# Selective state-space layer and routed expert feed-forward over 32 sequences

A Trainium2 kernel in raw Bass, and a series of changes to it. Each change is traced through the code, then its result is given.

The kernel runs 32 sequences through a software pipeline in which step `k` works on different stages of sequences `k - 3` to `k + 3` and loads `k + 4`. Each engine has its own in-order program: the tensor engine does all matmuls, the vector engine does scans, gating and routing, the scalar engine does table functions and PSUM copies, Pool builds `inject` and most read products, and the sync engine issues DMAs. All eight PSUM banks are taken by `decay_ps`, three work `banks` and `acc_ps`, so the smaller `_ps` names are views that share them in turn. Counting semaphores order reuse, and a wait names the number of increments that the sequence and group require. FFN gate and up weights are staged once and split into high and low parts, whose products are summed in three matmuls.

## The inputs

The reference program's inputs, by name, type and shape:

~~~text
L0_attn_x: float32 [32, 256, 128]
L0_attn_W_in: float32 [512, 128]
L0_attn_conv_w: float32 [256, 1, 4]
L0_attn_conv_b: float32 [256]
L0_attn_W_gate: float32 [96, 256]
L0_attn_W_delta: float32 [256, 64]
L0_attn_delta_bias: float32 [256]
L0_attn_A_log: float32 [256, 16]
L0_attn_D: float32 [256]
L0_attn_W_out: float32 [128, 256]
L0_ffn_gate_w: float32 [8, 128]
L0_ffn_w_gate: float32 [8, 128, 176]
L0_ffn_w_up: float32 [8, 128, 176]
L0_ffn_w_down: float32 [8, 176, 128]
L0_ffn_sw_gate: float32 [128, 352]
L0_ffn_sw_up: float32 [128, 352]
L0_ffn_sw_down: float32 [352, 128]
~~~

## The kernel

This version passes the check below. Parts that the changes do not touch are left out, as marked.

~~~python
import math
from contextlib import ExitStack
import concourse.bass as bass
from concourse import mybir
ALU = mybir.AluOpType
ACT = mybir.ActivationFunctionType
AX = mybir.AxisListType
F32 = mybir.dt.float32
F32R = mybir.dt.float32r
P = 128
SEQS, T, DIM = 32, 256, 128
HIDDEN, STATES, RANK, TAPS = 256, 16, 64, 4
HALVES = HIDDEN // P
TILES = T // P
GS = 4
CB = P // GS
JB = P // CB
SG = STATES // GS
GROUPS = HALVES * SG
GATES = RANK + 2 * STATES
EXPERTS, WIDTH, SHARED = 8, 176, 352
ROUTED = EXPERTS * WIDTH
FEATURES = ROUTED + SHARED
RCHUNKS = ROUTED // P
CHUNKS = -(-FEATURES // P)
LAST = FEATURES - (CHUNKS - 1) * P
NSH = CHUNKS - RCHUNKS
PADDED = CHUNKS * P
PAIRS = CHUNKS // 2
COMBS = 1 + (RCHUNKS - 1) // 2
PARTS = 2
STAGED, LOADED = 2, 5
FIRST, LAST_STEP = -3, SEQS + 2
PRODUCTS = ((0, 0), (1, 0), (0, 1))
EPS = 1e-5
SCALE = 2.5
LOW = 32
FILL = 6
RX, RU, RI, RS, RR, RP = 5, 3, 4, 3, 3, 3
OWN = (0, 4)
OTHERS = GROUPS - len(OWN)
GATE_BANK = [0, 2, 1, 0, 0, 0, 0]
UP_BANK = [1, 0, 2, 1, 1, 2, 1]
COMB_BANK = [0, 1, 0, 1, 0, 1]
def rows(chunk):
    return LAST if chunk == NSH - 1 else P
def others(n, q):
    return OTHERS * n + q - sum(o < q for o in OWN)
def of_others(at):
    n, i = divmod(at, OTHERS)
    return GROUPS * n + [q for q in range(GROUPS) if q not in OWN][i]
def own(n, q):
    return len(OWN) * n + OWN.index(q)
def owned_before(at):
    n, q = divmod(at, GROUPS)
    return len(OWN) * n + sum(o < q for o in OWN)
def comb_chunks(i):
    return [NSH] if i == 0 else [NSH - 1 + 2 * i, NSH + 2 * i]
def build(nc, x, W_in, conv_w, conv_b, W_gate, W_delta, delta_bias, A_log, Dskip, W_out,
          gate_w, w_gate, w_up, w_down, sw_gate, sw_up, sw_down, out):
    with ExitStack() as ctx:
        def sb(name, shape, dt=F32):
            return ctx.enter_context(nc.sbuf_tensor(name, shape, dt))
        def sem(name):
            return ctx.enter_context(nc.semaphore(name))
# ... lines 66 to 85 left out
        eps = sb("eps", [P, 1])
        wconv = [sb(f"wconv{i}", [DIM, HALVES, TAPS, P], F32R) for i in range(PARTS)]
        wo = [sb(f"wo{i}", [DIM, HALVES, P], F32R) for i in range(PARTS)]
        wg = sb("wg", [P, HALVES, GATES])
        wdelta = sb("wdelta", [GATES + 1, HALVES, P])
        wout = sb("wout", [P, HALVES, DIM])
        router = sb("router", [DIM, EXPERTS])
        router_parts = [sb(f"router_part{i}", [DIM, EXPERTS], F32R) for i in range(PARTS)]
        ffn_gate = [sb(f"ffn_gate{i}", [DIM, PADDED], F32R) for i in range(PARTS)]
        ffn_up = [sb(f"ffn_up{i}", [DIM, PADDED], F32R) for i in range(PARTS)]
        ffn_down = sb("ffn_down", [P, CHUNKS, DIM])
        ident = sb("ident", [P, P])
# ... lines 98 to 108 left out
        xn = sb("xn", [P, TILES, DIM])
        xnT_parts = [sb(f"xnT_part{i}", [DIM, TAPS - 1 + T], F32R) for i in range(PARTS)]
        u = [sb(f"u{i}", [P, HALVES, T]) for i in range(RU)]
        gate = [sb(f"gate{i}", [P, HALVES, T]) for i in range(2)]
# ... lines 113 to 121 left out
        xn2 = sb("xn2", [P, TILES, DIM])
        xn2T_parts = [[sb(f"xn2T{b}_part{i}", [DIM, T], F32R) for i in range(PARTS)] for b in range(2)]
        top = sb("top", [P, TILES])
        shifted = sb("shifted", [P, TILES, FILL + EXPERTS])
# ... lines 126 to 135 left out
        decay_ps = ctx.enter_context(nc.psum_tensor("decay_ps", [P, 2, JB, T], F32))
        banks = [ctx.enter_context(nc.psum_tensor(f"work{i}_ps", [P, 512], F32)) for i in range(3)]
        acc_ps = ctx.enter_context(nc.psum_tensor("acc_ps", [P, 512], F32))
# ... lines 139 to 153 left out
        bc_dram = nc.dram_tensor("bc_rows", (GS, 2, SG, T), F32).ap()
# ... lines 155 to 160 left out
        ffn_high = sem("ffn_high")
        ffn_ready = sem("ffn_ready")
        prep = sem("prep")
        prep_a = sem("prep_a")
# ... lines 165 to 187 left out
        gate_mm = sem("gate_mm")
        gate_done = sem("gate_done")
        g_mm = sem("g_mm")
        g_done = sem("g_done")
# ... lines 192 to 207 left out
        proj_mm = sem("proj_mm")
        x1_done = sem("x1_done")
        xn2T_mm = sem("xn2T_mm")
        xn2T_high = sem("xn2T_high")
# ... lines 212 to 219 left out
        comb_steps = sem("comb_steps")
        comb_split = sem("comb_split")
        combT_mm = sem("combT_mm")
        combT_done = sem("combT_done")
        ffg_mm = sem("ffg_mm")
        ffu_mm = sem("ffu_mm")
        silu_done = sem("silu_done")
        h_done = sem("h_done")
        cb_mm = sem("cb_mm")
        hc_done = sem("hc_done")
# ... lines 230 to 259 left out
        def count(value):
            return max(value, 0)
        def steps(body):
            for k in range(FIRST, LAST_STEP + 1):
                body(k, lambda lag: 0 <= k + lag < SEQS, lambda lag: 1 <= k + lag < SEQS)
# ... lines 265 to 267 left out
        ACT_WEIGHTS = 4 * HALVES
        EARLY_WEIGHTS = 4
        WEIGHTS = EARLY_WEIGHTS + 1 + HALVES + 1 + HALVES
        block = ctx.enter_context(nc.Block())
        @block.sync
        def _(sp):
# ... lines 274 to 280 left out
            def load_x(n):
                sp.wait_ge(x1_done, count(n - RX + 1))
                sp.dma_start(x_in[n % RX][:], x_t[n]).then_inc(x_loaded[n % RX], 16)
            def store(n):
                sp.wait_ge(result_done, n + 1)
                sp.dma_start(out_t[n], result[n % 2][:]).then_inc(stored[n % 2], 16)
            def rows_out(n):
                sp.wait_ge(g_done, n + 1)
                sp.wait_ge(b_in, 16 * n)
                sp.wait_ge(c_in, 16 * n)
                sp.dma_start(bc_dram.rearrange("s w g t -> (w g) s t"), g_sb[RANK:GATES, :]).then_inc(bc_out, 16)
            def spread_rows(n, which, landed):
                rows_of = bc_dram[:, which, :, :].rearrange("s g t -> s (g t)")
                sp.dma_start(bc[n % 2][:, which, :, :].rearrange("p g t -> p (g t)"),
                             rows_of.unsqueeze(0).broadcast_to([CB, GS, SG * T])).then_inc(landed, 16)
# ... lines 296 to 309 left out
            def spread_delta(n):
                sp.wait_ge(dd_done, n + 1)
                sp.wait_ge(du_done, n + 1)
                for half in range(HALVES):
                    spread_half(n, half)
# ... lines 315 to 324 left out
            for n in range(3, RX):
                load_x(n)
            def body(k, on, later):
                if on(-3):
                    store(k - 3)
                if k + 4 < SEQS and k + 4 >= LOADED:
                    load_x(k + 4)
                if later(1):
                    spread_delta(k + 1)
                if later(2):
                    rows_out(k + 2)
                if later(2):
                    spread_bc(k + 2)
            steps(body)
# ... lines 339 to 341 left out
        def _(pool):
# ... lines 343 to 354 left out
            def inject_group(n, q, many=1):
                half, g = divmod(q, SG)
                at = GROUPS * n + q
                if g == 0:
                    pool.wait_ge(rep_in[half], 16 * JB * (n + 1))
                    if half == 0:
                        pool.wait_ge(b_in, 16 * (n + 1))
                if n == 0 and q == STAGED:
                    pool.wait_ge(ffn_ready, PARTS)
                pool.wait_ge(state_done, count(at + many - RI))
                slot = at % RI
# ... lines 366 to 382 left out
            def shifts(m):
                pool.wait_ge(ln_rstd, m + 5)
                pool.tensor_tensor(shift[:], neg_mean[:], rstd[:], ALU.mult).then_inc(ln_shift, 1)
            def body(k, on, later):
                if on(0):
                    inject_group(k, 1)
                    inject_group(k, 2)
                    inject_group(k, 3)
                    read_group(k, 1)
                    inject_group(k, 4)
                    read_group(k, 2)
                    read_group(k, 3)
                    inject_group(k, 5)
                    inject_group(k, 6)
                    inject_group(k, 7)
                if later(3) or on(-1):
                    shifts(k - 1)
                if on(1):
                    inject_group(k + 1, 0)
                if on(0):
                    read_group(k, 5)
                    read_group(k, 6)
                    read_group(k, 7)
# ... lines 406 to 421 left out
        def _(act):
# ... lines 423 to 433 left out
            def silu(n, p):
                at = PAIRS * n + p
                act.wait_ge(ffg_mm, at + 1)
                act.wait_ge(h_done, count(at - 1))
                act.activation(g_silu[p % 2][:], banks[GATE_BANK[p]][:], ACT.Silu).then_inc(silu_done, 1)
            def decays(n, q):
                half, g = divmod(q, SG)
                at = GROUPS * n + q
                if g == 0:
                    act.wait_ge(rep_in[half], 16 * JB * (n + 1))
                if (q - 2) % GROUPS in OWN:
                    act.wait_ge(decay_zero, owned_before(at - 1) + 1)
                else:
                    act.wait_ge(state_done, count(at - 1))
                for j in range(JB):
                    col = (g * HALVES + half) * JB + j
                    last = act.activation(decay_ps[:, at % 2, j, 1:T], rep[(HALVES * n + half) % RP][:, j, 0, 1:T], ACT.Exp,
                                          scale=neg_a[:, col:col + 1])
                last.then_inc(decay_done, 1)
# ... lines 453 to 460 left out
            def rstds(m):
                act.wait_ge(ln_small, 2 * (m + 5))
                act.activation(rstd[:], log_var[:], ACT.Exp, scale=-0.5).then_inc(ln_rstd, 1)
# ... lines 464 to 478 left out
            def xn_high(n):
                act.wait_ge(xnT_mm, n + 1)
                act.wait_ge(gate_mm, n)
                act.copy(xnT_parts[0][:, TAPS - 1:], xnT_ps).then_inc(xnT_high, 1)
            def xn_low(n):
                act.wait_ge(xnT_rest, n + 1)
                act.copy(xnT_parts[1][:, TAPS - 1:], xnT_ps).then_inc(xnT_low, 1)
            def xn2_high(n):
                act.wait_ge(xn2T_mm, n + 1)
                act.wait_ge(ffu_mm, count(PAIRS * (n - 1)))
                act.copy(xn2T_parts[n % 2][0][:], xn2T_ps).then_inc(xn2T_high, 1)
            def xn2_low(n):
                act.wait_ge(xn2T_rest, n + 1)
                act.copy(xn2T_parts[n % 2][1][:], xn2T_ps).then_inc(xn2T_low, 1)
# ... lines 493 to 499 left out
            def gate_silu(n):
                act.wait_ge(gate_mm, n + 1)
                act.wait_ge(y_taken, count(HALVES * (n - 1)))
                act.activation(gate[n % 2][:].rearrange("p c t -> p (c t)"), gate_ps[:],
                               ACT.Silu).then_inc(gate_done, 1)
            def copy_g(n):
                act.wait_ge(g_mm, n + 1)
                act.wait_ge(bc_out, 16 * n)
                act.wait_ge(z_mm, n)
                act.copy(g_sb[0:GATES, :], g_ps).then_inc(g_done, 1)
            def copy_z(n):
                act.wait_ge(delta_done, n)
                act.wait_ge(z_mm, n + 1)
                act.copy(z_sb[:], z_ps).then_inc(z_copied, 1)
            def softplus(n):
                act.wait_ge(z_copied, n + 1)
                act.activation(delta_ps, z_sb[:], ACT.Softplus).then_inc(delta_done, 1)
            def copy_delta(n):
                act.wait_ge(du_done, n + 1)
                for half in range(HALVES):
                    act.wait_ge(rep_in[half], 16 * JB * n)
                act.copy(dd[:, :, 0, :], delta_ps).then_inc(dd_done, 1)
            def router_exps(n):
                act.wait_ge(shifted_done, n + 1)
                act.activation(expd[:], shifted[:, :, FILL:], ACT.Exp).then_inc(expd_done, 1)
                act.wait_ge(comb_steps, 4 * n)
                act.activation(scores[:, :, 1, :], shifted[:, :, FILL:], ACT.Exp, bias=small[:, 0:1]).then_inc(expd_done, 1)
            def copy_combT(n):
                act.wait_ge(combT_mm, n + 1)
                act.wait_ge(cb_mm, COMBS * n)
                act.copy(combT[:], combT_ps).then_inc(combT_done, 1)
            def body(k, on, later):
                if on(-2) or on(1):
                    act.preload_act_table_set("silu_and_others")
                if on(-2):
                    silu(k - 2, 0)
                    silu(k - 2, 1)
                if later(2):
                    norm1(k + 2)
                if on(-2):
                    silu(k - 2, 2)
                    silu(k - 2, 3)
                if on(1):
                    gate_silu(k + 1)
                if on(-2) or on(0):
                    act.preload_act_table_set("natural_log_exp_and_others")
                if on(-2):
                    router_exps(k - 2)
                if on(0):
                    decays(k, 2)
                if later(2):
                    xn_high(k + 2)
                if on(0):
                    decays(k, 3)
                if on(-2):
                    copy_combT(k - 2)
                if later(2):
                    xn_low(k + 2)
                if on(0):
                    decays(k, 4)
                if later(1):
                    act.preload_act_table_set("softplus")
                if on(-2):
                    act.wait_ge(combT_done, k - 1)
                if on(-2) and not on(-2):
                    act.wait_ge(comb_split, 2 * (k - 2) + 2)
                if later(1):
                    softplus(k + 1)
                if on(-2) or later(2):
                    act.preload_act_table_set("silu_and_others")
                if on(-2):
                    silu(k - 2, 4)
                if later(1):
                    copy_delta(k + 1)
                if k == -1:
                    act.wait_ge(weights_ready, WEIGHTS)
                    act.preload_act_table_set("natural_log_exp_and_others")
                    decays(0, 0)
                    decays(0, 1)
                    act.preload_act_table_set("silu_and_others")
                if later(2):
                    conv_silu(k + 2)
                if on(-2):
                    silu(k - 2, 5)
                if later(2):
                    copy_g(k + 2)
                if on(-2):
                    silu(k - 2, 6)
                if on(0) or later(3) or on(-1) or later(1):
                    act.preload_act_table_set("natural_log_exp_and_others")
                if on(0):
                    decays(k, 5)
                if later(3) or on(-1):
                    log_vars(k - 1)
                    rstds(k - 1)
                if on(0):
                    decays(k, 6)
                if on(-1):
                    norm2(k - 1)
                if later(2):
                    copy_z(k + 2)
                if on(0):
                    decays(k, 7)
                if on(-1):
                    xn2_high(k - 1)
                    xn2_low(k - 1)
                if later(1):
                    decays(k + 1, 0)
                    decays(k + 1, 1)
            log_vars(-4)
            rstds(-4)
            act.preload_act_table_set("silu_and_others")
            norm1(0)
            xn_high(0)
            xn_low(0)
            copy_weights()
            act.preload_act_table_set("silu_and_others")
            act.wait_ge(weights_ready, EARLY_WEIGHTS)
# ... lines 618 to 628 left out
        def _(dve):
# ... lines 630 to 638 left out
            def scan(n, q):
                at = GROUPS * n + q
                dve.wait_ge(decay_done, at + 1)
                dve.wait_ge(inject_done, at + 1)
                decays = decay_ps[:, at % 2].rearrange("p j t -> p (j t)")
                if q in OWN:
                    to = decays
                else:
                    dve.wait_ge(read_done, count(others(n, q) - RS + 1))
                    to = state[:, others(n, q) % RS].rearrange("p j t -> p (j t)")
                dve.tensor_tensor_scan(to, decays, inject[:, at % RI].rearrange("p j t -> p (j t)"), 0.0,
                                       ALU.mult, ALU.add).then_inc(state_done, 1)
# ... lines 651 to 658 left out
            def clear_first(n, q):
                dve.wait_ge(read_own_done, own(n, q) + 1)
                dve.memset(decay_ps[:, q % 2, :, 0:1], 0.0).then_inc(decay_zero, 1)
            def gated_up(n, p):
                at = PAIRS * n + p
                dve.wait_ge(ffu_mm, at + 1)
                dve.wait_ge(silu_done, at + 1)
                dve.wait_ge(down_mm, count(CHUNKS * (n - 1) + 2 * p + 2))
                dve.tensor_tensor(features[:, 2 * p:2 * p + 2, :].rearrange("p c t -> p (c t)"), g_silu[p % 2][:],
                                  banks[UP_BANK[p]][:], ALU.mult).then_inc(h_done, 1)
            def weigh(n, i):
                chunks = comb_chunks(i)
                to = features[:, chunks[0]:chunks[-1] + 1, :].rearrange("p c t -> p (c t)")
                dve.wait_ge(cb_mm, COMBS * n + i + 1)
                dve.wait_ge(h_done, PAIRS * n + chunks[-1] // 2 + 1)
                dve.tensor_tensor(to, to, banks[COMB_BANK[i]][:, 0:len(chunks) * T], ALU.mult).then_inc(hc_done, 1)
            def take_y(n, half):
                dve.wait_ge(sum_done, GROUPS * n + SG * (half + 1))
                dve.wait_ge(proj_mm, n)
                dve.wait_ge(gate_done, n + 1)
                dve.tensor_tensor(y_gated[:, half, :], y_ps, gate[n % 2][:, half, :], ALU.mult).then_inc(y_taken, 1)
            def stats_x(n):
                dve.wait_ge(x_loaded[n % RX], 16 * (n // RX + 1))
                dve.wait_ge(ln1_var, TILES * n)
                for j in range(TILES):
                    last = dve.bn_stats(stats1[:, j, :], x_in[n % RX][:, j, :])
                last.then_inc(stats1_done, 1)
            def moments_x(n):
                dve.wait_ge(stats1_done, n + 1)
                dve.wait_ge(ln_small, 2 * n)
                for j in range(TILES):
                    dve.bn_aggr(mean_var[:, j, :], stats1[:, j, :]).then_inc(ln1_var, 1)
            def stats_x1(n):
                dve.wait_ge(x1_done, n + 1)
                dve.wait_ge(ln2_var, TILES * n)
                for j in range(TILES):
                    last = dve.bn_stats(stats2[:, j, :], x1[n % 2][:, j, :])
                last.then_inc(stats2_done, 1)
            def moments_x1(n):
                dve.wait_ge(stats2_done, n + 1)
                dve.wait_ge(ln_small, 2 * (n + 4))
                for j in range(TILES):
                    dve.bn_aggr(mean_var[:, TILES + j, :], stats2[:, j, :]).then_inc(ln2_var, 1)
            def add_x1(n):
                dve.wait_ge(proj_mm, n + 1)
                dve.wait_ge(result_done, count(n - 1))
                dve.tensor_tensor(x1[n % 2][:].rearrange("p j d -> p (j d)"), proj_ps,
                                  x_in[n % RX][:].rearrange("p j d -> p (j d)"), ALU.add).then_inc(x1_done, 1)
            def add_result(n):
                dve.wait_ge(down_mm, CHUNKS * (n + 1))
                dve.wait_ge(stored[n % 2], 16 * (n // 2))
                dve.tensor_tensor(result[n % 2][:].rearrange("p j d -> p (j d)"), down_ps,
                                  x1[n % 2][:].rearrange("p j d -> p (j d)"), ALU.add).then_inc(result_done, 1)
            def times_u(n):
                dve.wait_ge(delta_done, n + 1)
                for half in range(HALVES):
                    dve.wait_ge(rep_in[half], 16 * JB * n)
                dve.tensor_tensor(dd[:, :, 1, :], delta_ps, u[n % RU][:], ALU.mult).then_inc(du_done, 1)
            def shift_logits(n):
                dve.wait_ge(logit_mm, n + 1)
                dve.tensor_reduce(top[:], logit_ps, AX.X, ALU.max).then_inc(top_done, 1)
                dve.wait_ge(top_done, n + 1)
                dve.tensor_tensor(shifted[:, :, FILL:], logit_ps, top[:].unsqueeze(2).broadcast_to([P, TILES, EXPERTS]),
                                  ALU.subtract).then_inc(shifted_done, 1)
            def best_eight(n):
                dve.wait_ge(shifted_done, n + 1)
                for j in range(TILES):
                    dve.max(out=best[:, j, :], in_=shifted[:, j, :]).then_inc(best_done, 1)
            def route(f):
                dve.wait_ge(best_done, TILES * (f + 1))
                for j in range(TILES):
                    dve.match_replace(out=marked_ps[:, j, :], in_to_replace=best[:, j, :], in_values=shifted[:, j, :],
                                      imm_value=1.0).then_inc(marked_done, 1)
                dve.wait_ge(marked_done, TILES * (f + 1))
                dve.wait_ge(expd_done, 2 * f + 1)
                dve.scalar_tensor_tensor(out=picked, in0=marked_ps[:, :, FILL:], scalar=1.0, in1=expd[:],
                                         op0=ALU.is_equal, op1=ALU.mult).then_inc(comb_steps, 1)
                dve.wait_ge(comb_steps, 4 * f + 1)
                dve.wait_ge(expd_done, 2 * f + 2)
                dve.tensor_reduce(denom[:], scores[:].rearrange("p j w e -> p j (w e)"), AX.X,
                                  ALU.add).then_inc(comb_steps, 1)
                dve.wait_ge(comb_steps, 4 * f + 2)
                dve.reciprocal(inv_ps, denom[:]).then_inc(comb_steps, 1)
                dve.wait_ge(comb_steps, 4 * f + 3)
                dve.scalar_tensor_tensor(out=comb_ps, in0=picked, scalar=SCALE,
                                         in1=inv_ps.unsqueeze(2).broadcast_to([P, TILES, EXPERTS]), op0=ALU.mult,
                                         op1=ALU.mult).then_inc(comb_steps, 1)
                dve.wait_ge(comb_steps, 4 * f + 4)
                dve.wait_ge(combT_mm, f)
                dve.tensor_copy(comb_parts[:, :, 0:EXPERTS], comb_ps).then_inc(comb_split, 1)
            def comb_low(f):
                dve.wait_ge(comb_split, 2 * f + 1)
                dve.tensor_tensor(comb_parts[:, :, LOW:LOW + EXPERTS], comb_ps, comb_parts[:, :, 0:EXPERTS].bitcast(F32),
                                  ALU.subtract).then_inc(comb_split, 1)
            def body(k, on, later):
                if k == -1:
                    dve.wait_ge(consts, 4)
                    dve.tensor_copy(csel[:], csel_rows).then_inc(csel_ready, 1)
                    dve.wait_ge(ffn_loaded, 16 * len(ffn_loads))
                    dve.wait_ge(padded, 2)
                    dve.tensor_copy(ffn_gate[0][:], gate_staged).then_inc(ffn_high, 1)
                    dve.tensor_copy(ffn_up[0][:], up_staged).then_inc(ffn_high, 1)
                    dve.wait_ge(ffn_high, PARTS)
                    dve.tensor_tensor(ffn_gate[1][:], gate_staged, ffn_gate[0][:].bitcast(F32),
                                      ALU.subtract).then_inc(ffn_ready, 1)
                    dve.tensor_tensor(ffn_up[1][:], up_staged, ffn_up[0][:].bitcast(F32),
                                      ALU.subtract).then_inc(ffn_ready, 1)
                    dve.wait_ge(ffn_ready, PARTS)
                if on(-2):
                    best_eight(k - 2)
                if on(0):
                    scan(k, 0)
                if on(-2):
                    gated_up(k - 2, 0)
                if on(0):
                    read_own_group(k, 0)
                    clear_first(k, 0)
                if on(-2):
                    gated_up(k - 2, 1)
                    gated_up(k - 2, 2)
                if on(-1):
                    take_y(k - 1, 1)
                if on(0):
                    scan(k, 1)
                if on(-2):
                    gated_up(k - 2, 3)
                    dve.wait_ge(h_done, PAIRS * (k - 2) + 4)
                if on(-2) and not on(-2):
                    dve.wait_ge(silu_done, PAIRS * (k - 2) + 3)
                if on(-2):
                    route(k - 2)
                if on(-3):
                    add_result(k - 3)
                if on(-2):
                    comb_low(k - 2)
                if on(0):
                    scan(k, 2)
                    scan(k, 3)
                if on(-1):
                    add_x1(k - 1)
                if on(0):
                    scan(k, 4)
                if later(1):
                    times_u(k + 1)
                if on(0):
                    take_y(k, 0)
                if later(3):
                    stats_x(k + 3)
                    moments_x(k + 3)
                if on(-2):
                    gated_up(k - 2, 4)
                if on(-1):
                    stats_x1(k - 1)
                if on(0):
                    read_own_group(k, 4)
                    clear_first(k, 4)
                if on(-2):
                    gated_up(k - 2, 5)
                    gated_up(k - 2, 6)
                if on(-1):
                    moments_x1(k - 1)
                if on(-2):
                    weigh(k - 2, 0)
                    weigh(k - 2, 1)
                if on(0):
                    scan(k, 5)
                if on(-2):
                    weigh(k - 2, 2)
                    weigh(k - 2, 3)
                if on(0):
                    scan(k, 6)
                    scan(k, 7)
                if on(-2):
                    weigh(k - 2, 4)
                if on(-1):
                    shift_logits(k - 1)
                if on(-2):
                    weigh(k - 2, 5)
            stats_x(0)
            moments_x(0)
            dve.wait_ge(conv_loaded, 16 * len(conv_loads))
# ... lines 840 to 877 left out
        def _(pe):
            def turn_conv():
                pe.wait_ge(consts, 1)
                pe.wait_ge(prep, PARTS + 7 + HALVES * TAPS)
                for half in range(HALVES):
                    for tap in range(TAPS):
# ... lines 884 to 899 left out
            def turn_xn(n):
                pe.wait_ge(ln1_done, n + 1)
                for j in range(TILES):
                    last = pe.matmul(xnT_ps[:, j * P:(j + 1) * P], xn[:, j, :], ident[:], start=(j == 0), stop=False,
                                     skip_group_check=True)
                last.then_inc(xnT_mm, 1)
            def turn_rest_xn(n):
                if n == 0:
                    pe.wait_ge(neg_ready, 1)
                pe.wait_ge(xnT_high, n + 1)
                pe.matmul(xnT_ps, neg_identr[:], xnT_parts[0][:, TAPS - 1:], start=False, stop=True,
                          skip_group_check=True).then_inc(xnT_rest, 1)
            def convolve(n, half):
                if half == 0:
                    if n == 0:
                        pe.wait_ge(conv_ready, PARTS * HALVES)
                    pe.wait_ge(xnT_low, n + 1)
                for w, d in PRODUCTS:
                    for tap in range(TAPS):
                        last = pe.matmul(conv_ps[:, half * T:(half + 1) * T], wconv[w][:, half, tap, :],
                                         xnT_parts[d][:, tap:tap + T], start=(w + d + tap == 0),
                                         stop=(d == 1 and tap == TAPS - 1))
                last.then_inc(conv_mm, 1)
            def gate_rows(n):
                if n == 0:
                    pe.wait_ge(weights_ready, WEIGHTS)
                    pe.wait_ge(consts, 2)
                    pe.wait_ge(z_copied, 1)
                    pe.wait_ge(du_done, 1)
                for half in range(HALVES):
                    for w, d in PRODUCTS:
                        last = pe.matmul(gate_ps[:, half * T:(half + 1) * T], wo[w][:, half, :],
                                         xnT_parts[d][:, TAPS - 1:], start=(w + d == 0), stop=(d == 1))
                last.then_inc(gate_mm, 1)
# ... lines 934 to 941 left out
            def project_z(n):
                pe.wait_ge(g_done, n + 1)
                for half in range(HALVES):
                    last = pe.matmul(z_ps[:, half, :], wdelta[:, half, :], g_sb[:], start=True, stop=True)
                last.then_inc(z_mm, 1)
            def skip_term(n, half):
                pe.matmul(y_ps, skip[:, half, :], u[n % RU][:, half, :], start=True, stop=False, skip_group_check=True)
            def sum_states(n, q):
                half, g = divmod(q, SG)
                if q in OWN:
                    pe.wait_ge(read_own_done, own(n, q) + 1)
                    products = read_own
                else:
                    pe.wait_ge(read_done, others(n, q) + 1)
                    products = read[:, others(n, q) % RR]
                for j in range(JB):
                    last = pe.matmul(y_ps[j * CB:(j + 1) * CB, :], sum_sel[:], products[:, j, :],
                                     start=False, stop=(g == SG - 1), skip_group_check=True)
                last.then_inc(sum_done, 1)
            def project_y(n):
                pe.wait_ge(y_taken, HALVES * (n + 1))
                for j in range(TILES):
                    for half in range(HALVES):
                        last = pe.matmul(proj_ps[:, j * DIM:(j + 1) * DIM], y_gated[:, half, j * P:(j + 1) * P],
                                         wout[:, half, :], start=(half == 0), stop=(half == HALVES - 1))
                last.then_inc(proj_mm, 1)
# ... lines 968 to 973 left out
            def turn_rest_xn2(n):
                pe.wait_ge(xn2T_high, n + 1)
                pe.matmul(xn2T_ps, neg_identr[:], xn2T_parts[n % 2][0][:], start=False, stop=True,
                          skip_group_check=True).then_inc(xn2T_rest, 1)
# ... lines 978 to 984 left out
            def gates(n, p):
                if n == 0 and p == 0:
                    pe.wait_ge(ffn_ready, PARTS)
                    pe.wait_ge(ffn_loaded, 16 * len(ffn_loads))
                for side in range(2):
                    chunk = 2 * p + side
                    for w, d in PRODUCTS:
                        last = pe.matmul(banks[GATE_BANK[p]][:, side * T:(side + 1) * T],
                                         ffn_gate[w][:, chunk * P:(chunk + 1) * P], xn2T_parts[n % 2][d][:],
                                         start=(w + d == 0), stop=(d == 1))
                last.then_inc(ffg_mm, 1)
            def ups(n, p):
                for side in range(2):
                    chunk = 2 * p + side
                    for w, d in PRODUCTS:
                        last = pe.matmul(banks[UP_BANK[p]][:, side * T:(side + 1) * T],
                                         ffn_up[w][:, chunk * P:(chunk + 1) * P], xn2T_parts[n % 2][d][:],
                                         start=(w + d == 0), stop=(d == 1))
                last.then_inc(ffu_mm, 1)
            def turn_comb(n):
                pe.wait_ge(comb_split, 2 * n + 2)
                for j in range(TILES):
                    last = pe.transpose(combT_ps[:, j * P:(j + 1) * P], comb_parts[:, j, :].bitcast(F32), ident[:])
                last.then_inc(combT_mm, 1)
            def spread_comb(n, i):
                if i == 0:
                    if n == 0:
                        pe.wait_ge(csel_ready, 1)
                    pe.wait_ge(combT_done, n + 1)
                for at, chunk in enumerate(comb_chunks(i)):
                    last = pe.matmul(banks[COMB_BANK[i]][:, at * T:(at + 1) * T], csel[:, (chunk - NSH) * P:(chunk - NSH + 1) * P],
                                     combT[:], start=True, stop=True)
                last.then_inc(cb_mm, 1)
            def down(n, chunk, fresh=False):
                r = rows(chunk)
                if chunk in (0, 2):
                    pe.wait_ge(h_done, PAIRS * n + chunk // 2 + 1)
                elif chunk == NSH or chunk % 2 == 0:
                    pe.wait_ge(hc_done, COMBS * n + (chunk - NSH + 1) // 2 + 1)
                for j in range(TILES):
                    last = pe.matmul(down_ps[:, j * DIM:(j + 1) * DIM], features[0:r, chunk, j * P:(j + 1) * P],
                                     ffn_down[0:r, chunk, :], start=fresh and j == 0, stop=(chunk == CHUNKS - 1),
                                     skip_group_check=True)
                last.then_inc(down_mm, 1)
            def body(k, on, later):
                if on(-3):
                    down(k - 3, 10)
                    pe.wait_ge(hc_done, COMBS * (k - 3) + 5)
                if on(-2):
                    gates(k - 2, 0)
                if on(-3):
                    pe.wait_ge(hc_done, COMBS * (k - 3) + 6)
                if on(-2):
                    ups(k - 2, 0)
                    pe.wait_ge(shifted_done, k - 1)
                    gates(k - 2, 1)
                    pe.wait_ge(silu_done, PAIRS * (k - 2) + 1)
                    ups(k - 2, 1)
                    pe.wait_ge(h_done, PAIRS * (k - 2) + 1)
                    gates(k - 2, 2)
                    pe.wait_ge(silu_done, PAIRS * (k - 2) + 2)
                    ups(k - 2, 2)
                if on(-1):
                    sum_states(k - 1, 7)
                if on(-2):
                    pe.wait_ge(h_done, PAIRS * (k - 2) + 2)
                    gates(k - 2, 3)
                    pe.wait_ge(h_done, PAIRS * (k - 2) + 3)
                if on(1):
                    gate_rows(k + 1)
                if on(-2):
                    pe.wait_ge(silu_done, PAIRS * (k - 2) + 3)
                    ups(k - 2, 3)
                if on(-1):
                    pe.wait_ge(y_taken, HALVES * (k - 1) + 2)
                if on(-3):
                    down(k - 3, 11)
                    down(k - 3, 12)
                    down(k - 3, 13)
                if on(-2):
                    pe.wait_ge(silu_done, PAIRS * (k - 2) + 4)
                if on(-1):
                    project_y(k - 1)
                if on(1):
                    pe.wait_ge(gate_done, k + 2)
                if later(2):
                    turn_xn(k + 2)
                if on(-2):
                    pe.wait_ge(comb_split, 2 * (k - 2) + 2)
                if on(-2) and not on(-2):
                    pe.wait_ge(h_done, PAIRS * (k - 2) + 4)
                if on(-2):
                    turn_comb(k - 2)
                if on(-3):
                    pe.wait_ge(result_done, k - 2)
                if on(0):
                    skip_term(k, 0)
                    sum_states(k, 0)
                if later(2):
                    turn_rest_xn(k + 2)
                if on(0):
                    sum_states(k, 1)
                if on(2):
                    pe.wait_ge(xnT_low, k + 3)
                if later(2):
                    convolve(k + 2, 0)
                    convolve(k + 2, 1)
                if on(0):
                    sum_states(k, 2)
                if on(-1):
                    pe.wait_ge(x1_done, k)
                if on(-2):
                    gates(k - 2, 4)
                if on(0):
                    sum_states(k, 3)
                if on(-2):
                    pe.wait_ge(silu_done, PAIRS * (k - 2) + 5)
                    gates(k - 2, 5)
                if on(1):
                    pe.wait_ge(dd_done, k + 2)
                if on(-2) and not on(1):
                    pe.wait_ge(combT_done, k - 1)
                if on(-2):
                    ups(k - 2, 4)
                if on(2):
                    pe.wait_ge(u_done, k + 3)
                if later(2):
                    project_g(k + 2)
                if on(-2):
                    pe.wait_ge(silu_done, PAIRS * (k - 2) + 6)
                    gates(k - 2, 6)
                if on(2):
                    pe.wait_ge(g_done, k + 3)
                if on(-2):
                    ups(k - 2, 5)
                    pe.wait_ge(h_done, PAIRS * (k - 2) + 5)
                    ups(k - 2, 6)
                if on(0):
                    pe.wait_ge(y_taken, HALVES * k + 1)
                    skip_term(k, 1)
                    sum_states(k, 4)
                if on(-2):
                    pe.wait_ge(silu_done, PAIRS * (k - 2) + 7)
                    spread_comb(k - 2, 0)
                    pe.wait_ge(h_done, PAIRS * (k - 2) + 7)
                    spread_comb(k - 2, 1)
                    down(k - 2, 0, fresh=k >= SEQS)
                    down(k - 2, 1)
                    pe.wait_ge(hc_done, COMBS * (k - 2) + 1)
                    spread_comb(k - 2, 2)
                    pe.wait_ge(hc_done, COMBS * (k - 2) + 2)
                    spread_comb(k - 2, 3)
                    down(k - 2, 2)
                    pe.wait_ge(h_done, PAIRS * (k - 2) + 6)
                if later(2):
                    project_z(k + 2)
                if on(-2):
                    down(k - 2, 3)
                    down(k - 2, 4)
                    down(k - 2, 5)
                if on(2):
                    pe.wait_ge(z_copied, k + 3)
                if on(-1):
                    turn_xn2(k - 1)
                if on(-2):
                    down(k - 2, 6)
                    down(k - 2, 7)
                    down(k - 2, 8)
                if on(-1):
                    turn_rest_xn2(k - 1)
                if on(-2):
                    down(k - 2, 9)
                    pe.wait_ge(hc_done, COMBS * (k - 2) + 3)
                    spread_comb(k - 2, 4)
# ... lines 1159 to 1164 left out
                if on(0):
                    sum_states(k, 5)
                    sum_states(k, 6)
            turn_conv()
            turn_xn(0)
# ... lines 1170 to 1176 left out
_INS = ['L0_attn_x', 'L0_attn_W_in', 'L0_attn_conv_w', 'L0_attn_conv_b', 'L0_attn_W_gate', 'L0_attn_W_delta',
        'L0_attn_delta_bias', 'L0_attn_A_log', 'L0_attn_D', 'L0_attn_W_out', 'L0_ffn_gate_w', 'L0_ffn_w_gate',
        'L0_ffn_w_up', 'L0_ffn_w_down', 'L0_ffn_sw_gate', 'L0_ffn_sw_up', 'L0_ffn_sw_down']
def kernel(**inputs):
# ... lines 1181 to 1186 left out
    for name in _INS:
        a = _np.ascontiguousarray(inputs[name])
        arrays[f"in_{name}_dram"] = a
        args.append(nc.dram_tensor(f"in_{name}_dram", a.shape, _mybir.dt.from_np(a.dtype), kind="ExternalInput").ap())
    args.append(nc.dram_tensor("out_0_dram", (SEQS, T, DIM), _mybir.dt.float32, kind="ExternalOutput").ap())
# ... lines 1192 to 1195 left out
~~~

## The check

Each version is built for the chip and then run in the instruction-level simulator with its race detector on. The run must end, and the outputs must be finite and agree with the reference within bounds. A version can fail by a data race (a PSUM bank conflict among them), a semaphore race, a deadlock, NaN or inf, wrong values, a read of memory that it has not written, or a refusal by the build. The simulator fills memory that was never written with NaN and refuses most reads of bytes that still belong to an earlier tile.

## Change 1, to the kernel above

This one passes the check and is taken as given; some later changes start from it.

~~~diff
--- before.py
+++ after.py
@@ -751,7 +751,7 @@
                 dve.tensor_tensor(comb_parts[:, :, LOW:LOW + EXPERTS], comb_ps, comb_parts[:, :, 0:EXPERTS].bitcast(F32),
                                   ALU.subtract).then_inc(comb_split, 1)
             def body(k, on, later):
-                if k == -1:
+                if k == 0:
                     dve.wait_ge(consts, 4)
                     dve.tensor_copy(csel[:], csel_rows).then_inc(csel_ready, 1)
                     dve.wait_ge(ffn_loaded, 16 * len(ffn_loads))
@@ -763,7 +763,6 @@
                                       ALU.subtract).then_inc(ffn_ready, 1)
                     dve.tensor_tensor(ffn_up[1][:], up_staged, ffn_up[0][:].bitcast(F32),
                                       ALU.subtract).then_inc(ffn_ready, 1)
-                    dve.wait_ge(ffn_ready, PARTS)
                 if on(-2):
                     best_eight(k - 2)
                 if on(0):
~~~

## Change 2, on top of change 1

~~~diff
--- before.py
+++ after.py
@@ -763,6 +763,7 @@
                                       ALU.subtract).then_inc(ffn_ready, 1)
                     dve.tensor_tensor(ffn_up[1][:], up_staged, ffn_up[0][:].bitcast(F32),
                                       ALU.subtract).then_inc(ffn_ready, 1)
+                    dve.wait_ge(ffn_ready, PARTS)
                 if on(-2):
                     best_eight(k - 2)
                 if on(0):
@@ -1101,8 +1102,6 @@
                     gates(k - 2, 5)
                 if on(1):
                     pe.wait_ge(dd_done, k + 2)
-                if on(-2) and not on(1):
-                    pe.wait_ge(combT_done, k - 1)
                 if on(-2):
                     ups(k - 2, 4)
                 if on(2):
~~~

The change puts back the vector engine's wait on `ffn_ready` after the weight split and removes the tensor engine's wait on `combT_done` before `ups(k - 2, 4)` in steps without `on(1)`. Two things are to be checked: whether `ups(k - 2, 4)` in those steps writes its bank only after `copy_combT` has read `combT_ps`, and whether `spread_comb(k - 2, 0)` reads `combT` only after `combT_done` covers it.

The removed wait acted in steps 31, 32 and 33, where `on(-2)` holds and `on(1)` does not. `UP_BANK[4]` is 1, so `ups(k - 2, 4)` writes `banks[1]`. Ahead of it the tensor engine still runs `pe.wait_ge(silu_done, PAIRS * (k - 2) + 5)`, a count that `silu(k - 2, 4)` raises. On the scalar queue that call stands behind `act.wait_ge(combT_done, k - 1)`. `copy_combT` adds one per sequence, so `k - 1` is reached only when `copy_combT(k - 2)` has finished reading `combT_ps`. The `silu_done` wait therefore carries the same order to the tensor engine.

`spread_comb(k - 2, 0)` enters with `i == 0` and runs its own `pe.wait_ge(combT_done, n + 1)`. With `n = k - 2` this is `k - 1`, and it precedes the first matmul that takes `combT[:]`.

The restored vector wait asks for `PARTS`, which is 2. The two subtractions directly above it add one each and need nothing issued behind it, so the vector engine passes it.

Verdict: it passes the check.

Result: the version passed the check.

## Change 3, on top of change 1

~~~diff
--- before.py
+++ after.py
@@ -559,11 +559,6 @@
                     decays(k, 4)
                 if later(1):
                     act.preload_act_table_set("softplus")
-                if on(-2):
-                    act.wait_ge(combT_done, k - 1)
-                if on(-2) and not on(-2):
-                    act.wait_ge(comb_split, 2 * (k - 2) + 2)
-                if later(1):
                     softplus(k + 1)
                 if on(-2) or later(2):
                     act.preload_act_table_set("silu_and_others")
@@ -763,6 +758,7 @@
                                       ALU.subtract).then_inc(ffn_ready, 1)
                     dve.tensor_tensor(ffn_up[1][:], up_staged, ffn_up[0][:].bitcast(F32),
                                       ALU.subtract).then_inc(ffn_ready, 1)
+                    dve.wait_ge(ffn_ready, PARTS)
                 if on(-2):
                     best_eight(k - 2)
                 if on(0):
@@ -781,10 +777,6 @@
                     scan(k, 1)
                 if on(-2):
                     gated_up(k - 2, 3)
-                    dve.wait_ge(h_done, PAIRS * (k - 2) + 4)
-                if on(-2) and not on(-2):
-                    dve.wait_ge(silu_done, PAIRS * (k - 2) + 3)
-                if on(-2):
                     route(k - 2)
                 if on(-3):
                     add_result(k - 3)
~~~

The change removes the `combT_done` wait before `softplus`, the `h_done` wait before `route` and two doubly conditioned waits, and restores the vector wait on `ffn_ready`. Two things are to be checked: whether `route` writes `marked_ps` only after `gated_up(k - 2, 3)` has finished with any bytes they share, and whether `softplus(k + 1)` writes `delta_ps` only after `copy_combT` has finished with any `combT_ps` bytes there.

`gated_up(k - 2, 3)` reads `banks[UP_BANK[3]]`, which is `banks[1]`, the tensor `work1_ps`, and raises `h_done` to `PAIRS * (k - 2) + 4`. The deleted vector wait named exactly that count. The instruction's only PSUM operand is `banks[1]`, and `route` opens by writing PSUM, so this bank is what the wait protected: `marked_ps` overlays it. What remains before `match_replace` is `best_done`, raised at the head of the step. The `ffu_mm` wait adds little: `ups(k - 2, 3)` follows `h_done` at `PAIRS * (k - 2) + 3`, which covers the vector queue only as far as `gated_up(k - 2, 2)`. In step 2 `match_replace` writes `banks[1]` with nothing ordering it after that read, a data race under the check.

`ups(k - 2, 4)` also fills `banks[1]`, behind `dd_done` or `combT_done`, so `delta_ps`, 512 columns wide, and `combT_ps` share it. Between `copy_combT(k - 2)` and `softplus(k + 1)` the waits on `xnT_rest`, `rep_in`, `state_done` and `z_copied` do not cover the copy. This second fault comes later, because `copy_combT(0)` needs `comb_split` from `route(0)`.

Verdict: it fails with a data race.

Result: the version failed with a data race.

~~~text
RaceCondition: Single-core race (core 0)
WRITE(work1_ps) without proper synchronization with prior op READ(work1_ps) which is DVE instruction #106, but this WRITE is only synchronized with DVE instructions through #103.
Prior Instruction I-6417 : DVE TensorTensor wait:S[down_mm]>=0 out=[dt.float32@features_set+1536:[[3584, 128], [1, 512]]] in=[dt.float32@g_silu1_set:[[512, 128], [1, 512]], dt.float32@work1_ps_set:[[512, 128], [1, 512]]] op=AluOpType.mult  update:S[h_done]++1
Current Instruction I-6419 : DVE MatchReplace wait:S[best_done]>=2 out=[dt.float32@work1_ps_set:[[512, 128], [1, 14]]] in=[dt.float32@best_set:[[16, 128], [1, 8]], dt.float32@shifted_set:[[28, 128], [1, 14]]] imm_value=1.0  update:S[marked_done]++1
~~~

## Change 4, to the kernel above

~~~diff
--- before.py
+++ after.py
@@ -1054,36 +1054,35 @@
                     gate_rows(k + 1)
                 if on(-2):
                     pe.wait_ge(silu_done, PAIRS * (k - 2) + 3)
-                    ups(k - 2, 3)
+                    ups(k - 2, 2)
                 if on(-1):
                     pe.wait_ge(y_taken, HALVES * (k - 1) + 2)
                 if on(-3):
+                    down(k - 3, 7)
+                    down(k - 3, 8)
+                    down(k - 3, 9)
+                    down(k - 3, 10)
                     down(k - 3, 11)
                     down(k - 3, 12)
                     down(k - 3, 13)
-                if on(-2):
-                    pe.wait_ge(silu_done, PAIRS * (k - 2) + 4)
-                if on(-1):
-                    project_y(k - 1)
                 if on(1):
                     pe.wait_ge(gate_done, k + 2)
+                if on(-1):
+                    project_y(k - 1)
+                if on(-2):
+                    pe.wait_ge(h_done, PAIRS * (k - 2) + 3)
                 if later(2):
                     turn_xn(k + 2)
-                if on(-2):
-                    pe.wait_ge(comb_split, 2 * (k - 2) + 2)
-                if on(-2) and not on(-2):
-                    pe.wait_ge(h_done, PAIRS * (k - 2) + 4)
-                if on(-2):
-                    turn_comb(k - 2)
                 if on(-3):
                     pe.wait_ge(result_done, k - 2)
                 if on(0):
                     skip_term(k, 0)
-                    sum_states(k, 0)
+                if on(-1):
+                    pe.wait_ge(x1_done, k)
+                if on(-2):
+                    ups(k - 2, 3)
                 if later(2):
                     turn_rest_xn(k + 2)
-                if on(0):
-                    sum_states(k, 1)
                 if on(2):
                     pe.wait_ge(xnT_low, k + 3)
                 if later(2):
~~~

The change reworks a stretch of the tensor engine's step, adding `ups(k - 2, 2)` and four `down` calls, dropping `turn_comb` and two `sum_states` calls, moving `project_y` and `ups(k - 2, 3)`, and adding and dropping waits. Two things are to be checked: whether `sum_done`, `combT_mm`, `ffu_mm` and `down_mm` advance per sequence by the counts their waiters assume, and whether `x1_done` can reach `k` before `ups(k - 2, 3)` is issued.

`take_y(n, half)` waits for `sum_done` at `GROUPS * n + SG * (half + 1)`, and each `sum_states` call adds one. Without `sum_states(k, 0)` and `sum_states(k, 1)` a sequence gets six increments instead of eight. In step 0 only `sum_states(0, 2)` and `sum_states(0, 3)` precede `pe.wait_ge(y_taken, HALVES * k + 1)`, so `sum_done` stands at 2. On the vector queue `take_y(0, 0)` needs 4, so `y_taken` stays 0. The tensor engine needs `y_taken` at 1 and cannot reach `sum_states(0, 4)` behind that wait. Each queue holds what the other waits for, and both stop.

The other counts are wrong too: `combT_mm` loses its printed source, `ffu_mm` gains one and `down_mm` four per sequence. Those calls first run in steps 2 and 3.

`add_x1(k - 1)` follows `gated_up(k - 2, 3)`, whose `ffu_mm` need of 4 in sequence 0 is met by the second `ups(0, 2)`. `x1_done` is thus not held by `ups(0, 3)`, but `banks[1]` is read before `ups(0, 3)` fills it. Step 0 blocks before either.

Verdict: it deadlocks.

Result: the version deadlocked.

~~~text
DeadlockException: Deadlock detected!
simulate(): machine quiescent with 41 timeline(s) still parked — deadlock:
  core 0 I-1029: parked on SemWait { wait: SyncWait { sync_type: semaphore, id: 127, ant_name: Some("ln_rstd"), wait_mode: sem_ge_imm, wait_value: Some(4), wait_reg: None }, receive_overhead_ns: 35 }
  core 0 I-1032: parked on DeviceAcquire { device: Engine { engine: Pool, component: WAIT_STAGE }, role: OTHER, parts: DeviceParts { mask: 65535, mode: 0 } }
  core 0 I-11162: parked on DeviceAcquire { device: Engine { engine: PE, component: WAIT_STAGE }, role: OTHER, parts: DeviceParts { mask: 65535, mode: 0 } }
  core 0 I-11162: parked on SemWait { wait: SyncWait { sync_type: semaphore, id: 157, ant_name: Some("y_taken"), wait_mode: sem_ge_imm, wait_value: Some(1), wait_reg: None }, receive_overhead_ns: 29 }
[cut]
~~~
